# A change to a kernel

A Trainium2 kernel in Tile for eight cores. Each change is traced through the code before it is run; then its result is given, and at the end why.

## The inputs

From the reference program:

~~~python
kernel_name = 'mk_seq_preln_d1_jaxref_r8_f7ae14'
_drawn_inputs = setup_float32
def setup_float32(seed: int=0):
    np.random.seed(seed)
    _w = jnp.asarray
    def _L0_attn_setup():
        import jax, jax.numpy as jnp
        import numpy as np
        DIM = 128
        HEADS = 16
        NEG = 10000000000.0
        def split_heads(v, heads):
            b, s, d = v.shape
            hd = d // heads
            v = v.reshape(b, s, hd, heads)
            return jnp.transpose(v, (0, 3, 1, 2))
        def merge_heads(v):
            b, h, s, hd = v.shape
            v = jnp.transpose(v, (0, 2, 3, 1))
            return v.reshape(b, s, h * hd)
        key = jax.random.key(0)
        kx, kq, kk, kv, ko = jax.random.split(key, 5)
        x = jax.random.normal(kx, (2, 256, DIM), dtype=jnp.float32)
        qw = 0.05 * jax.random.normal(kq, (DIM, DIM), dtype=jnp.float32)
        kw = 0.05 * jax.random.normal(kk, (DIM, DIM), dtype=jnp.float32)
        vw = 0.05 * jax.random.normal(kv, (DIM, DIM), dtype=jnp.float32)
        ow = 0.05 * jax.random.normal(ko, (DIM, DIM), dtype=jnp.float32)
        return {'x': x, 'qw': qw, 'kw': kw, 'vw': vw, 'ow': ow}
    _L0_attn_in = _L0_attn_setup()
    def _L0_ffn_setup():
        import jax, jax.numpy as jnp
        import numpy as np
        D_MODEL, D_FF, N_EXPERTS, TOP_K = (128, 512, 8, 2)
        B, S = (2, 256)
        key = jax.random.key(0)
        ks = jax.random.split(key, 7)
        scale = 0.02
        return {'x': jax.random.normal(ks[0], (B, S, D_MODEL), dtype=jnp.float32), 'W1': jax.random.normal(ks[1], (N_EXPERTS, D_MODEL, D_FF), dtype=jnp.float32) * scale, 'b1': jnp.zeros((N_EXPERTS, D_FF), dtype=jnp.float32), 'W2': jax.random.normal(ks[2], (N_EXPERTS, D_FF, D_MODEL), dtype=jnp.float32) * scale, 'b2': jnp.zeros((N_EXPERTS, D_MODEL), dtype=jnp.float32), 'Wg': jax.random.normal(ks[3], (D_MODEL, N_EXPERTS), dtype=jnp.float32) * scale, 'bg': jnp.zeros((N_EXPERTS,), dtype=jnp.float32)}
    _L0_ffn_in = _L0_ffn_setup()
    _d = {'L0_attn_x': _L0_attn_in['x'], 'L0_attn_qw': _L0_attn_in['qw'], 'L0_attn_kw': _L0_attn_in['kw'], 'L0_attn_vw': _L0_attn_in['vw'], 'L0_attn_ow': _L0_attn_in['ow'], 'L0_ffn_W1': _L0_ffn_in['W1'], 'L0_ffn_b1': _L0_ffn_in['b1'], 'L0_ffn_W2': _L0_ffn_in['W2'], 'L0_ffn_b2': _L0_ffn_in['b2'], 'L0_ffn_Wg': _L0_ffn_in['Wg'], 'L0_ffn_bg': _L0_ffn_in['bg']}
    _x0 = _d['L0_attn_x']
    _d['L0_attn_x'] = jax.random.normal(jax.random.fold_in(jax.random.key(0), 1), (4, 512, 128), dtype=_x0.dtype)
    del _x0
    return _d
def setup_float32(seed=0):
    import zlib
    import numpy as np
    out = dict(_drawn_inputs(seed))
    spreads = {'L0_ffn_b1': (0.0, 0.461), 'L0_ffn_b2': (0.0, 0.1), 'L0_ffn_bg': (0.0, 0.1)}
    factors = {'L0_attn_qw': 8.0, 'L0_attn_kw': 8.0}
    for name, (base, spread) in spreads.items():
        noise = np.random.default_rng([zlib.crc32(name.encode()), seed]).standard_normal(out[name].shape)
        drawn = base * np.exp(spread * noise) if base else spread * noise
        out[name] = jnp.asarray(drawn.astype(out[name].dtype))
    for name, factor in factors.items():
        out[name] = (out[name] * factor).astype(out[name].dtype)
    return out
def setup_inputs():
    return {k: jnp.asarray(v).astype(jnp.bfloat16) for k, v in setup_float32(0).items()}
~~~

## The kernel

This version passes the check below.

~~~python
import contextlib
import numpy as np
import ml_dtypes
import concourse.bass as bass
from concourse import mybir
from concourse.libnrt import (
    PhysicalAddress,
    get_dma_mask_from_physical,
    logical_to_physical_core_id,
)
BF = mybir.dt.bfloat16
F32 = mybir.dt.float32
AF = mybir.ActivationFunctionType
OP = mybir.AluOpType
ET = mybir.EngineType
H, HD, E = 16, 8, 8
EPS = 1e-5
def bc(ap, dim, n):
    shape = list(ap.shape)
    shape[dim] = n
    return ap.broadcast_to(shape)
def input_shard_spec():
    return {"L0_attn_x": (("core_a", "core_b"), None, None)}
def _masks():
    m = np.zeros((2, 128, 64), dtype=np.float32)
    pk = np.arange(64)[:, None]
    pq = np.arange(64)[None, :]
    for own in range(2):
        for kp in range(2):
            keep = (2 * pk + kp) <= (2 * pq + own)
            m[own, kp * 64 : (kp + 1) * 64] = np.where(keep, 3.0e38, 0.0)
    return m
def _masks_1():
    m = np.zeros((2, 128, 3, 32), dtype=np.float32)
    row = np.arange(128)[:, None]
    pk, kp = row // 64 * 32 + row % 32, row // 32 % 2
    pq = np.arange(32)[None, :]
    for own in range(2):
        up = np.where(2 * pk + kp <= 2 * (32 + pq) + own, 3.0e38, 0.0)
        lo = np.where(2 * (row % 32) + kp <= 2 * pq + own, 3.0e38, 0.0)
        m[own, :, 0], m[own, :, 1], m[own, :, 2] = up, up, lo
    return np.concatenate([_masks(), m.reshape(2, 128, 96)], axis=2).astype(ml_dtypes.bfloat16)
def _masks_q():
    m = np.zeros((2, 128, 2, 2, 128), dtype=np.float32)
    pq = np.arange(128)[:, None]
    k = np.arange(128)[None, :]
    order = ((k % 64, k // 64), (k // 64 * 32 + k % 32, k // 32 % 2))
    for own in range(2):
        for j, (pk, kp) in enumerate(order):
            for b in range(2):
                keep = 2 * (64 * b + pk) + kp <= 2 * pq + own
                m[own, :, j, b] = np.where(keep, 3.0e38, -3.0e38)
    return m.astype(ml_dtypes.bfloat16)
LO, HI = 1.0e-30, 1.0e30
def _head_mask():
    s = 1.0 / np.sqrt(np.float32(128.0))
    r = np.arange(128)
    m = np.zeros((128, 4), dtype=np.float32)
    m[r, (r % 32) // 8] = s
    return m
def kernel(tc, ins, outs):
    nc = tc.nc
    x = ins["L0_attn_x"]
    out = outs[0]
    mask_d = nc.inline_tensor(_masks_1(), name="mask_c")
    maskq_d = nc.inline_tensor(_masks_q(), name="maskq_c")
    ident_d = nc.inline_tensor(np.eye(128, dtype=np.float32).astype(ml_dtypes.bfloat16), name="ident_c")
    cst = np.zeros((128, 24), dtype=np.float32)
    cst[:, 0:8] = -np.arange(8, dtype=np.float32) * 2.0 ** -21
    cst[:, 8:16] = np.where(np.arange(8) % 2 == 0, 1.0, 0.5)
    cst[:, 16:20] = _head_mask()
    cst[:, 21] = np.e
    cst[0:8, 20] = np.where(np.arange(8) % 2 == 0, 1.0, 2.0)
    cst_d = nc.inline_tensor(cst, name="const_c")
    zero_d = nc.inline_tensor(np.zeros((1, 4104), dtype=ml_dtypes.bfloat16), name="zero_c")
    with contextlib.ExitStack() as es:
        sb = es.enter_context(tc.sbuf_pool(name="sb", bufs=1))
        ps = es.enter_context(tc.psum_pool(name="ps", bufs=3))
        pm = es.enter_context(tc.psum_pool(name="pm", bufs=2))
        _body(tc, nc, ins, x, out, (mask_d, maskq_d), ident_d, cst_d, zero_d, es, sb, ps, pm)
def _body(tc, nc, ins, x, out, masks_d, ident_d, cst_d, zero_d, es, sb, ps, pm):
    es.enter_context(tc.manual_schedule(engines={ET.PE, ET.Activation, ET.DVE, ET.Pool, ET.SP}))
    mask_d, maskq_d = masks_d
    V_, S_, G_, T_, Y_ = nc.vector, nc.scalar, nc.gpsimd, nc.tensor, nc.sync
    turn = [0]
    def stile(shape, dt, name):
        turn[0] += 1
        return ps.tile(shape, dt, name=name, offset=4096 * ((turn[0] - 1) % 3), bufs=1)
    x_all = [sb.tile([128, 2, 128], BF, name=f"x_all{j}") for j in range(2)]
    xv = x[0].rearrange("(j p r) d -> j p r d", j=2, p=128, r=2)
    wk = sb.tile([128, 128], BF, name="wk")
    wq = sb.tile([128, 128], BF, name="wq")
    wv = sb.tile([128, 128], BF, name="wv")
    wo = sb.tile([128, 128], BF, name="wo")
    ident = sb.tile([128, 128], BF, name="ident")
    cg = sb.tile([128, 24], F32, name="cg")
    mask = sb.tile([128, 160], BF, name="mask")
    maskq = sb.tile([128, 2, 256], BF, name="maskq")
    x_own = sb.tile([128, 2, 128], BF, name="x_own")
    w1 = sb.tile([128, E, 512], BF, name="w1")
    w1b = sb.tile([128, E, 512], BF, name="w1b")
    wg = sb.tile([128, 8], BF, name="wg")
    wgb = sb.tile([128, 8], BF, name="wgb")
    w2 = sb.tile([128, E, 4, 128], BF, name="w2")
    b2 = sb.tile([128, E, 128], BF, name="b2")
    b2o = sb.tile([128, 128], BF, name="b2o")
    b2x = sb.tile([128, 4, 128], BF, name="b2x")
    w1v = ins["L0_ffn_W1"][:, :, :].rearrange("e d f -> d e f")
    hm = cg[:, 16:20]
    Y_.dma_start(out=x_all[0][:], in_=xv[0])
    S_.dma_start(out=x_all[1][:], in_=xv[1])
    G_.dma_start(out=ident[:], in_=ident_d[:])
    Y_.dma_start(out=wk[:], in_=ins["L0_attn_kw"][:, :])
    S_.dma_start(out=wq[:], in_=ins["L0_attn_qw"][:, :])
    G_.dma_start(out=cg[:], in_=cst_d[:])
    S_.preload_act_table_set("natural_log_exp_and_others")
    par = T_.partition_id() % 2
    Y_.dma_start(out=wv[:], in_=ins["L0_attn_vw"][:, :])
    G_.dma_start(out=wg[1:128, :], in_=ins["L0_ffn_Wg"][1:128, :])
    G_.dma_start(out=wg[0:1, :], in_=ins["L0_ffn_bg"][:].rearrange("(o e) -> o e", o=1))
    G_.memset(wgb[0:1, :], 0.0)
    G_.dma_start(out=wgb[1:128, :], in_=bc(ins["L0_ffn_Wg"][0:1, :], 0, 127))
    par_s = Y_.partition_id() % 2
    Y_.dma_start(out=mask[:], in_=mask_d[bass.ds(par_s, 1)].rearrange("o p q -> (o p) q"))
    xo = x[0].rearrange("(j p r) d -> r p j d", j=2, p=128, r=2)
    def big(hlf):
        e4 = slice(1 - hlf, 8, 2)
        Y_.dma_start(out=w1[1:128, e4, :], in_=w1v[1:128, e4, :])
        Y_.dma_start(out=w1b[1:128, e4, :], in_=bc(w1v[0:1, e4, :], 0, 127))
    def late_loads():
        Y_.dma_start(out=b2[0:1], in_=ins["L0_ffn_b2"][:, :].rearrange("(o e) d -> o e d", o=1))
        Y_.dma_start(out=w1[0:1, :, :], in_=ins["L0_ffn_b1"][:, :].rearrange("(o e) f -> o e f", o=1))
        Y_.dma_start(out=w1b[0:1, :, :], in_=zero_d[:, 0:4096].rearrange("o (e f) -> o e f", e=8))
        big(0)
        Y_.dma_start(out=b2p[0:8, :], in_=ins["L0_ffn_b2"][:, :])
        Y_.dma_start(out=x_own[:], in_=xo[bass.ds(par_s, 1)].rearrange("o p j d -> (o p) j d"))
        Y_.dma_start(out=wo[:], in_=ins["L0_attn_ow"][:, :])
        big(1)
        Y_.dma_start(out=w2[:], in_=ins["L0_ffn_W2"][:, :, :].rearrange("e (p f) d -> p e f d", f=4))
        Y_.dma_start(out=maskq[:], in_=maskq_d[bass.ds(par_s, 1)].rearrange("o q j b k -> (o q) j (b k)"))
    warm = sb.tile([128, 512], BF, name="warm")
    KT = sb.tile([128, 4, 128], BF, name="KT")
    combz = sb.tile([128, 128], BF, name="combz")
    combb = sb.tile([128, 128], BF, name="combb")
    b2p = sb.tile([128, 128], BF, name="b2p")
    x1b = sb.tile([128, 128], F32, name="x1b")
    V = sb.tile([128, 4, H, 9], BF, name="V")
    P0 = [sb.tile([128, 4, 256], BF, name=f"P0_{r}") for r in range(4)]
    P1 = [sb.tile([128, 2, 448], BF, name=f"P1_{r}") for r in range(8)]
    D1 = [sb.tile([128, 2, 320], BF, name=f"D1_{r}") for r in range(4)]
    KX = sb.tile([128, 2, 2, 128], BF, name="KX")
    VX = sb.tile([128, 4, 4, 18], BF, name="VX")
    G = sb.tile([128, 4, 2, 2, 128], BF, name="G")
    xn2 = [sb.tile([128, 128], BF, name=f"xn2_{j}") for j in range(2)]
    ones = sb.tile([128, 128], BF, name="ones")
    epsc = sb.tile([128, 1], F32, name="epsc")
    mh = sb.tile([128, 1], F32, name="mh")
    V_.memset(warm[:], 0.0)
    V_.memset(epsc[:], EPS)
    V_.memset(mh[:], -0.5)
    wps = stile([128, 2, 512], F32, "wps")
    def dummy(n, cols=512):
        for _ in range(n):
            T_.matmul(wps[:, 0, 0:cols], warm[:, 0:128], warm[:, 0:cols], start=True, stop=True)
    dummy(5)
    for t in P0:
        V_.memset(t[:, :, 0:64], 0.0)
    for t in P1:
        V_.memset(t[:, :, 0:32], 0.0)
    V_.memset(V[:, :, :, 8:9], 1.0)
    for j in range(2):
        V_.memset(xn2[j][:, 0:1], 1.0)
    V_.memset(b2[:], 0.0)
    V_.memset(ones[:], 1.0)
    V_.memset(b2p[:], 0.0)
    late_loads()
    xT = sb.tile([128, 4, 128], BF, name="xT")
    Qx = [sb.tile([128, 4, 128], BF, name=f"Qx{j}") for j in range(2)]
    wq_p = sb.tile([128, 128], BF, name="wqp")
    wk_p = sb.tile([128, 128], BF, name="wkp")
    wv_p = wv[:].rearrange("k (d h) -> k h d", h=H)
    mv = [sb.tile([128, 2, 2], F32, name=f"mv{j}") for j in range(2)]
    rs = [sb.tile([128, 2, 1], F32, name=f"rs{j}") for j in range(2)]
    xn = [sb.tile([128, 2, 128], BF, name=f"xn{j}") for j in range(2)]
    def stats(j):
        st = sb.tile([128, 2, 6], F32, name=f"st{j}")
        for r in range(2):
            V_.bn_stats(st[:, r, :], x_all[j][:, r, :])
        for r in range(2):
            V_.bn_aggr(mv[j][:, r, :], st[:, r, :])
        for r in (slice(0, 1), slice(1, 2)) if j == 0 else (slice(0, 2),):
            S_.activation(rs[j][:, r], mv[j][:, r, 1:2], AF.Ln, bias=epsc[:], scale=1.0)
        for r in (slice(0, 1), slice(1, 2)) if j == 0 else (slice(0, 2),):
            S_.activation(rs[j][:, r], rs[j][:, r], AF.Exp, scale=-0.5)
    def norm(j, r, eng=V_):
        eng.tensor_scalar(xn[j][:, r, :], x_all[j][:, r, :], mv[j][:, r, 0:1], rs[j][:, r, :], OP.subtract, OP.mult)
    def trans(j):
        pt_ = stile([128, 2048], BF, "pt")
        pt = pt_[:, 0:256].rearrange("p (r q) -> p r q", r=2)
        for r in range(2):
            T_.transpose(pt[:, r, :], xn[j][:, r, :], ident[:])
        return pt
    def xt_evac(pt):
        V_.tensor_copy(
            xT[:, 2:4, :].rearrange("d b (h r q) -> d r (b h) q", h=2, r=2),
            pt.rearrange("d r (c q) -> d r c q", c=4),
        )
    def kq_mm(j):
        if j == 0:
            pq = pm.tile([128, 512], F32, name="pq", tag="m")[:]
            pk = pm.tile([128, 512], F32, name="pk", tag="m")[:]
        else:
            pkq = pm.tile([128, 512], F32, name="pkq", tag="m")
            pk, pq = pkq[:, 0:256], pkq[:, 256:384]
        if j == 0:
            own = xT[:, 0:2, bass.ds(par * 64, 64)]
        else:
            own = xT[:, 2:4, :].rearrange("d b (h w) -> d (b h) w", h=2)[:, :, bass.ds(par * 32, 32)]
        T_.matmul(pq[:, 0:128], wq_p[:], own)
        T_.matmul(pk[:, 0:256], wk_p[:], xT[:, 2 * j : 2 * j + 2, :])
        return pk, pq
    def k_evac(eng, j, pk):
        eng(KT[:, 2 * j : 2 * j + 2, :], pk[:, 0:256].rearrange("p (b k) -> p b k", b=2))
    def q_evac(j, pq, i0, n):
        V_.tensor_tensor(
            Qx[j][:, i0 : i0 + n, :],
            bc(pq[:, 0:128].unsqueeze(1), 1, n),
            bc(hm[:, i0 : i0 + n].unsqueeze(2), 2, 128),
            OP.mult,
        )
    def v_mm(j):
        pv = pm.tile([128, 4, 128], F32, name="pv", tag="m")
        for b in range(2):
            T_.matmul(pv[:, b, :], xT[:, 2 * j + b, :], wv_p)
        if j:
            for b in range(2):
                T_.matmul(pv[:, 2 + b, :], xT[:].rearrange("d b k -> d (b k)")[:, 128 * b + 192 : 128 * b + 320], wv_p)
        return pv
    def v_evac(j, pv):
        V_.tensor_copy(
            V[:, 2 * j : 2 * j + 2, :, 0:8].rearrange("k b h d -> k (b h) d"),
            pv[:, 0:2, :].rearrange("k b (h d) -> k (b h) d", d=8),
        )
    def vx_evac(pv, n):
        k = slice(64 * n, 64 * n + 64)
        V_.tensor_copy(
            VX[k, :, :, 9 * n : 9 * n + 8],
            pv[k, 2 * n : 2 * n + 2, :].rearrange("k b (c n i d) -> k (b c) n i d", c=2, n=2, d=8)[:, :, n],
        )
    def kx():
        for g in range(4):
            k = slice(32 * g, 32 * g + 32)
            V_.tensor_copy(KX[k, g // 2, :, 64 * (g % 2) : 64 * (g % 2) + 64], KT[k, 2:4, 0:64])
    attn = [sb.tile([128, 128], BF, name=f"attn{j}") for j in range(2)]
    rounds = [(0, gp, ip) for ip in range(2) for gp in range(2)] + [(1, gp, i) for i in range(4) for gp in range(2)]
    O = [None, None]
    m1 = mask[:, 0:64].unsqueeze(1)
    mU = mask[:, 64:96].unsqueeze(1)
    mBP = mask[:, 96:160].rearrange("k (s q) -> k s q", s=2).unsqueeze(1)
    def S1(dst, g, i, j, blk, q0):
        T_.matmul(
            dst,
            KT[32 * g : 32 * g + 32, blk, :],
            Qx[j][32 * g : 32 * g + 32, i, q0:128],
            start=True,
            stop=True,
            skip_group_check=True,
        )
    def S_tiles(warmup):
        s = [stile([128, 2, 512], F32, "s") for _ in range(2)]
        for _ in range(warmup):
            T_.matmul(s[0][:, 0, :], warm[:, 0:128], warm[:], start=True, stop=True, skip_group_check=True)
        return s
    def S(r, s=None):
        j, _, ip = rounds[r]
        s = s or S_tiles(0)
        if j == 0:
            for i2 in range(2):
                for blk, c0, q0, n in ((0, 64, 0, 128), (1, 0, 64, 64)):
                    for g in range(4):
                        c = 192 * i2 + c0
                        S1(s[g // 2][:, g % 2, c : c + n], g, 2 * ip + i2, 0, blk, q0)
        else:
            for blk, c0, q0, n in ((2, 0, 32, 96), (0, 96, 0, 128), (1, 224, 0, 128), (3, 352, 96, 32)):
                for g in range(4):
                    S1(s[g // 2][:, g % 2, c0 : c0 + n], g, ip, 1, blk, q0)
            for c in range(2):
                for b in range(2):
                    T_.matmul(s[c][:, b, 384:416], KX[:, c, b, :], Qx[1][:, ip, 64 * b : 64 * b + 32],
                              start=True, stop=True, skip_group_check=True)
        return s
    def ex(r, s):
        j = rounds[r][0]
        if j == 0:
            S_.activation(
                P0[r][:].rearrange("k (g i) c -> k g i c", g=2)[:, :, :, 64:256],
                s[:, :, 0:384].rearrange("k g (i c) -> k g i c", i=2),
                AF.Exp,
            )
        else:
            S_.activation(P1[r - 4][:, :, 32:448], s[:, :, 0:416], AF.Exp)
    def mk(r):
        if r < 4:
            dv = P0[r][:, :, 64:192].rearrange("k h (s q) -> k h s q", s=2)
            V_.tensor_tensor(dv, dv, bc(bc(m1.unsqueeze(1), 1, 4), 2, 2), OP.min)
        else:
            t, d = P1[r - 4], D1[r % 4]
            V_.tensor_tensor(
                d[:, :, 96:288].rearrange("k n (s q) -> k n s q", s=2)[:, :, :, 0:32],
                t[:, :, 384:448].rearrange("k n (s q) -> k n s q", s=2),
                bc(mBP, 1, 2),
                OP.min,
            )
            V_.tensor_tensor(t[:, :, 32:64], t[:, :, 32:64], bc(mU, 1, 2), OP.min)
    O_bank = []
    def o_new():
        O_bank.append(pm.tile([128, 512], F32, name="O", tag="m"))
        return O_bank[-1][:, 0 : 9 * H].rearrange("q (h d) -> q h d", h=H)
    def keep_warm(n):
        for _ in range(n):
            T_.matmul(O_bank[-1][:, 144:512], warm[:, 0:128], warm[:, 144:512], start=True, stop=True,
                      skip_group_check=True)
    def PV(r):
        j, gp, ip = rounds[r]
        if O[j] is None:
            O[j] = o_new()
        if j == 0:
            todo = [((2 * gp + gg) * 4 + 2 * ip + i2, P0[r][:, gg * 2 + i2, :], ((0, 128), (1, 0)))
                    for gg in range(2) for i2 in range(2)]
        else:
            d = D1[r % 4]
            todo = []
            for gg in range(2):
                t = P1[r - 4][:, gg]
                for n, (blk, st) in enumerate(
                    ((0, t[:, 128:256]), (1, t[:, 256:384]), (3, d[:, gg, 0:128]), (2, t[:, 0:128]))
                ):
                    hh = (2 * gp + gg) * 4 + ip
                    T_.matmul(O[1][:, hh, :], st, V[:, blk, hh, :], start=(n == 0 and gg == 0), stop=False,
                              skip_group_check=True)
            for b in range(2):
                hh = 8 * gp + ip
                T_.matmul(O[1][:, hh : hh + 5 : 4, :], d[:, b, 192 - 64 * b : 320 - 64 * b], VX[:, 2 * b + gp, ip, :],
                          start=False, stop=(b == 1), skip_group_check=True)
        for hh, p, blks in todo:
            for n, (blk, c) in enumerate(blks):
                T_.matmul(O[j][:, hh, :], p[:, c : c + 128], V[:, blk, hh, :],
                          start=(n == 0), stop=(n == len(blks) - 1))
    rc = [sb.tile([128, H, 1], F32, name=f"rc{j}") for j in range(2)]
    def fin_a(j):
        V_.reciprocal(rc[j][:], O[j][:, :, 8:9])
    def fin_b(j):
        V_.tensor_tensor(
            attn[j][:].rearrange("q (d h) -> q h d", h=H), O[j][:, :, 0:8], bc(rc[j][:], 2, 8), OP.mult
        )
    x1 = [sb.tile([128, 128], F32, name=f"x1_{j}") for j in range(2)]
    xn2T = [sb.tile([128, 128], BF, name=f"xn2T{j}") for j in range(2)]
    comb = [sb.tile([128, 8], F32, name=f"comb{j}") for j in range(2)]
    atS = [sb.tile([128, 128], BF, name=f"atS{j}") for j in range(2)]
    mv2 = [sb.tile([128, 2], F32, name=f"mv2{j}") for j in range(2)]
    rs2 = [sb.tile([128, 1], F32, name=f"rs2{j}") for j in range(2)]
    def small(j, shape, dt, name):
        return pm.tile(shape, dt, name=name, tag="m")
    def mid_t(j, warmup=0):
        at = small(j, [128, 512], BF, "at")
        for n in range(warmup):
            T_.transpose(at[:, 128 + 128 * n : 256 + 128 * n], warm[:, 0:128], ident[:])
        T_.transpose(at[:, 0:128], attn[j][:], ident[:])
        return lambda: V_.tensor_copy(atS[j][:], at[:, 0:128])
    pos = [None, None]
    def mid_p(j):
        pos[j] = small(j, [128, 512], F32, "po")
        T_.matmul(pos[j][:, 0:128], atS[j][:], wo[:])
    st2 = [sb.tile([128, 6], F32, name=f"st2{j}") for j in range(2)]
    def mid_o1(j):
        V_.tensor_tensor(x1[j][:], pos[j][:, 0:128], x_own[:, j, :], OP.add)
        V_.bn_stats(st2[j][:], x1[j][:])
    def mid_o2(j):
        V_.bn_aggr(mv2[j][:], st2[j][:])
        V_.tensor_scalar(rs2[j][:], mv2[j][:, 1:2], EPS, None, OP.add)
        if not j:
            mid_r(j)
    def mid_o_gate():
        gate_wc(0)
        V_.tensor_tensor(x1[1][:], pos[1][:, 0:128], x_own[:, 1, :], OP.add)
        gate_wc(1)
        V_.bn_stats(st2[1][:], x1[1][:])
        gate_wc(2)
        V_.bn_aggr(mv2[1][:], st2[1][:])
        V_.tensor_scalar(rs2[1][:], mv2[1][:, 1:2], EPS, None, OP.add)
        gate_wc(3)
        gate_wc(4)
        gate_wc(5)
    def mid_o(j):
        mid_o1(j)
        mid_o2(j)
    def mid_r(j):
        G_.tensor_tensor(rs2[j][:], rs2[j][:], mh[:], OP.pow)
    def mid_n(j):
        V_.tensor_scalar(xn2[j][:, 1:128], x1[j][:, 1:128], mv2[j][:, 0:1], rs2[j][:], OP.subtract, OP.mult)
    xts = [None, None]
    def mid_xt(j, bank=None):
        if bank is None:
            xts[j] = small(j, [128, 128], BF, "xt")
        else:
            xts[j] = ps.tile([128, 128], BF, name="xtb", offset=2048 * bank, bufs=1)
        T_.transpose(xts[j][:], xn2[j][:], ident[:])
    def mid_xe(j):
        V_.tensor_copy(xn2T[j][:], xts[j][:])
    def mid_x(j):
        mid_xt(j)
        mid_xe(j)
    L = [sb.tile([128, 8], F32, name=f"L{j}") for j in range(2)]
    t8 = [sb.tile([128, 8], F32, name=f"t8{j}") for j in range(2)]
    gb = [sb.tile([128, 1], F32, name=f"gb{j}") for j in range(2)]
    th = [sb.tile([128, 8], F32, name=f"th{j}") for j in range(2)]
    gps = [None, None]
    def gate_mm(j, dst=None):
        gps[j] = small(j, [128, 40], F32, "gp") if dst is None else dst
        T_.matmul(gps[j][:, 0:8], xn2T[j][:], wg[:])
    def gate_l(j):
        V_.tensor_tensor(L[j][:], gps[j][:, 0:8], cg[:, 0:8], OP.add)
    def gate_a(j):
        V_.max(t8[j][:], L[j][:])
        G_.tensor_scalar(gb[j][:], t8[j][:, 0:1], t8[j][:, 1:2], -0.5, OP.add, OP.mult)
    def gate_t(j):
        S_.activation(th[j][:], L[j][:], AF.Tanh, bias=gb[j][:], scale=1.0)
    cT = sb.tile([128, 128], BF, name="cT")
    cZ = sb.tile([128, 128], BF, name="cZ")
    cmb = [sb.tile([128, 8], F32, name=f"cm{j}") for j in range(2)]
    def gate_c(j, doubled):
        c = cmb[j]
        G_.tensor_scalar(c[:], L[j][:], t8[j][:, 1:2], 0.5, OP.is_ge, OP.mult)
        if doubled:
            G_.tensor_tensor(c[:], c[:], cg[:, 8:16], OP.mult)
    def gate_u(j):
        u = sb.tile([128, 8], F32, name=f"cu{j}")
        G_.tensor_scalar(u[:], th[j][:], 1.0, None, OP.add)
        G_.tensor_tensor(comb[j][:], u[:], cmb[j][:], OP.mult)
        if j:
            G_.tensor_tensor(combb[:, 0:8], u[:], cmb[j][:], OP.mult)
    gs = sb.tile([128, 1], F32, name="gs")
    ge = sb.tile([128, 2], F32, name="ge")
    gw = sb.tile([128, 2], F32, name="gw")
    gab = sb.tile([128, 2, 8], F32, name="gab")
    def gate_w():
        V_.max(t8[0][:], L[0][:])
        V_.tensor_tensor(ge[:, 0:1], t8[0][:, 1:2], t8[0][:, 0:1], OP.subtract)
        G_.tensor_tensor(ge[:, 1:2], cg[:, 21:22], ge[:, 0:1], OP.pow)
    def gate_wc(step):
        if step == 0:
            V_.tensor_scalar(gs[:], ge[:, 1:2], 1.0, None, OP.add)
        elif step == 1:
            V_.reciprocal(gw[:, 0:1], gs[:])
        elif step == 2:
            V_.tensor_tensor(gw[:, 1:2], ge[:, 1:2], gw[:, 0:1], OP.mult)
        elif step < 5:
            n = step - 3
            V_.tensor_scalar(gab[:, n], L[0][:], t8[0][:, n : n + 1], gw[:, n : n + 1], OP.is_ge, OP.mult)
        else:
            V_.tensor_tensor(combz[:, 0:8], gab[:, 0], gab[:, 1], OP.max)
            V_.tensor_tensor(comb[0][:], gab[:, 0], gab[:, 1], OP.max)
    def gate_b(j, doubled):
        gate_c(j, doubled)
        gate_u(j)
    ok = [sb.tile([128, 2, H], BF, name=f"ok{j}") for j in range(2)]
    okc = sb.tile([128, 2 * H], BF, name="okc")
    cnt = sb.tile([1, 1], mybir.dt.int32, name="cnt")
    def ok_rows(j):
        r = rc[j][:].rearrange("q h o -> q (h o)")
        G_.tensor_scalar(ok[j][:, 0], r, 1.0 / HI, None, OP.is_gt)
        G_.tensor_scalar(ok[j][:, 1], r, 1.0 / LO, None, OP.is_lt)
        G_.tensor_tensor(okc[:, j * H : (j + 1) * H], ok[j][:, 0], ok[j][:, 1], OP.mult)
    def ok_count(dst):
        T_.matmul(dst, ones[:], okc[:], start=True, stop=True, skip_group_check=True)
    def ok_sum(dst):
        with nc.allow_low_precision(reason="a count of at most 4096"):
            V_.reduce_sum(out=cnt[:], in_=dst, axis=mybir.AxisListType.X)
    def load_ok(engines):
        return nc.values_load(
            cnt[0:1, 0:1], engines=engines, skip_runtime_bounds_check_because="it is only compared, never an address"
        )
    def attn_max(j):
        O[j] = o_new()
        nb = 2 + 2 * j
        for hh in range(H):
            g, i = hh // 4, hh % 4
            sq = stile([128, 2, 512], F32, "sq")[:, 0, 0 : nb * 128]
            T_.matmul(sq, Qx[j][32 * g : 32 * g + 32, i, :], KT[32 * g : 32 * g + 32, 0:nb, :])
            sm = sb.tile([128, 512], F32, name="sm", tag="sm", bufs=2)[:, 0 : nb * 128]
            n0 = 256 * j
            if j:
                V_.tensor_copy(sm[:, 0:n0], sq[:, 0:n0])
            V_.tensor_tensor(sm[:, n0 : n0 + 256], sq[:, n0 : n0 + 256], maskq[:, j], OP.min)
            mx = sb.tile([128, 1], F32, name="mx", tag="mx", bufs=2)
            V_.reduce_max(out=mx[:], in_=sm, axis=mybir.AxisListType.X)
            V_.tensor_scalar(mx[:], mx[:], -1.0, None, OP.mult)
            pr = sb.tile([128, 512], BF, name="pr", tag="pr", bufs=2)
            S_.activation(pr[:, 0 : nb * 128], sm, AF.Exp, bias=mx[:])
            pT = stile([128, 2048], BF, "pT")
            for b in range(nb):
                T_.transpose(pT[:, b * 128 : (b + 1) * 128], pr[:, b * 128 : (b + 1) * 128], ident[:])
            pS = sb.tile([128, 512], BF, name="pS", tag="pS", bufs=2)
            V_.tensor_copy(pS[:, 0 : nb * 128], pT[:, 0 : nb * 128])
            for b in range(nb):
                T_.matmul(O[j][:, hh, :], pS[:, b * 128 : (b + 1) * 128], V[:, b, hh, :],
                          start=(b == 0), stop=(b == nb - 1))
    res = [sb.tile([128, 128], BF, name=f"res{j}") for j in range(2)]
    def h_new():
        return stile([128, 2, 4, 128], F32, "h")
    def h1_mm(j, h, ei, e):
        for f in range(4):
            T_.matmul(h[:, ei, f, :], w1[:, e, f::4], xn2T[j][:])
    def h_mm(j, es_):
        h = h_new()
        for ei, e in enumerate(es_):
            h1_mm(j, h, ei, e)
        return h
    def gelu(h, k, n):
        a = sb.tile([128, n, 4, 128], BF, name="ag", tag=f"ag{n}", bufs=6)
        S_.activation(a[:], h[:, k : k + n], AF.Gelu)
        return a
    def silu_t(h):
        a = sb.tile([128, 2, 4, 128], BF, name="at", tag="at", bufs=2)
        S_.activation(a[:], h[:], AF.Silu)
        return a
    def tanh(h, k):
        t = sb.tile([128, 4, 128], BF, name="t", tag="t", bufs=4)
        S_.activation(t[:], h[:, k], AF.Tanh, scale=0.5)
        return t
    def silu(t, h, k):
        a = sb.tile([128, 4, 128], BF, name="as", tag="as", bufs=8)
        V_.scalar_tensor_tensor(a[:], t[:], 1.0, h[:, k], OP.add, OP.mult)
        return a
    def y_new(bank=None):
        if bank is None:
            return pm.tile([128, 4, 128], F32, name="y", tag="m")
        return ps.tile([128, 4, 128], F32, name="yb", offset=2048 * bank, bufs=1)
    def y_bank(j, es_, doubled=False, bank=None, bias=True):
        y = y_new(bank)
        if bias:
            y_b2(j, y, es_, 0, doubled)
        return y
    def y_b2(j, y, es_, k, doubled=False):
        n = len(es_)
        b = b2x[:, es_[0] // 2 : es_[0] // 2 + n, :] if doubled else b2[:, es_[0] : es_[-1] + 1 : 2, :]
        T_.matmul(y[:, k : k + n, :], xn2T[j][:], b, start=True, stop=False, skip_group_check=True)
    def y_mm(y, a, e, start=False):
        for f in range(4):
            T_.matmul(y, a[:, f, :], w2[:, e, f, :], start=(start and f == 0), stop=(f == 3), skip_group_check=True)
    def y_acc(j, y, k, e, src, dst):
        if src is None:
            V_.tensor_scalar(dst[:], y[:, k, :], comb[j][:, e : e + 1], None, OP.mult)
        else:
            V_.scalar_tensor_tensor(dst[:], y[:, k, :], comb[j][:, e : e + 1], src[:], OP.mult, OP.add)
    prods = []
    def y_prod(j, y, es_):
        p = sb.tile([128, 4, 128], F32, name=f"p{len(prods)}")
        st = es_[1] - es_[0]
        cm = comb[j][:, es_[0] : es_[-1] + 1 : st]
        V_.tensor_tensor(p[:], y[:], bc(cm.unsqueeze(2), 2, 128), OP.mult)
        prods.append(p)
        return p
    def y_prod_act(j, y, es_):
        p = sb.tile([128, 4, 128], F32, name=f"p{len(prods)}")
        for k, e in enumerate(es_):
            S_.activation(p[:, k], y[:, k], AF.Copy, scale=comb[j][:, e : e + 1])
        prods.append(p)
        return p
    def p0_add(a, b):
        G_.tensor_tensor(a, a, b, OP.add)
    def wsub(e, eng=G_):
        eng.tensor_tensor(w1[:, e, :], w1[:, e, :], w1b[:, e, :], OP.subtract)
    stats(0)
    G_.tensor_copy(wk_p[:].rearrange("k (h d) -> k h d", h=H), wk[:].rearrange("k (d h) -> k h d", h=H))
    G_.tensor_copy(wq_p[:].rearrange("k (h d) -> k h d", h=H), wq[:].rearrange("k (d h) -> k h d", h=H))
    G_.memset(KX[:], 0.0)
    G_.memset(G[:].bitcast(F32), 0.0)
    G_.memset(VX[:], 0.0)
    G_.memset(VX[0:64, :, :, 8:9], 1.0)
    G_.memset(VX[64:128, :, :, 17:18], 1.0)
    for t in D1:
        G_.memset(t[:].bitcast(F32), 0.0)
    G_.memset(b2o[:], 0.0)
    G_.memset(combb[:], 0.0)
    G_.memset(combz[:], 0.0)
    cc = es.enter_context(tc.collective(replica_groups=[list(range(8))], shared_outs=[G[:]], sems=2))
    G_.tensor_tensor(wg[:], wg[:], wgb[:], OP.subtract)
    for e in (1, 3, 5):
        wsub(e)
    stats(1)
    norm(0, 0)
    norm(0, 1)
    pt0 = [pm.tile([128, 1024], BF, name="pt0", tag="m")[:, 0:128], stile([128, 2048], BF, "pt0")[:, 0:128]]
    for r in range(2):
        T_.transpose(pt0[r], xn[0][:, r, :], ident[:])
    norm(1, 0)
    for r, copy in ((0, S_.copy), (1, V_.tensor_copy)):
        copy(xT[:, 0:2, 64 * r : 64 * r + 64], pt0[r].rearrange("d (b q) -> d b q", b=2))
    dummy(1)
    pk0, pq0 = kq_mm(0)
    norm(1, 1)
    k_evac(S_.copy, 0, pk0)
    q_evac(0, pq0, 0, 1)
    q_evac(0, pq0, 1, 1)
    pt1 = trans(1)
    s = {}
    dummy(1)
    s[0], s[1] = S(0)
    xt_evac(pt1)
    pv0 = v_mm(0)
    q_evac(0, pq0, 2, 2)
    ex(0, s[0])
    v_evac(0, pv0)
    pk1, pq1 = kq_mm(1)
    mk(0)
    ex(1, s[1])
    s[2], s[3] = S(2)
    O[0] = o_new()
    keep_warm(2)
    PV(0)
    keep_warm(3)
    k_evac(V_.tensor_copy, 1, pk1)
    q_evac(1, pq1, 0, 2)
    kx()
    ex(2, s[2])
    ex(3, s[3])
    s[4], s[5] = S(4)
    mk(1)
    PV(1)
    keep_warm(1)
    mk(2)
    PV(2)
    mk(3)
    PV(3)
    q_evac(1, pq1, 2, 2)
    ex(4, s[4])
    s[6], s[7] = S(6)
    pv1 = v_mm(1)
    fin_a(0)
    fin_b(0)
    e_at = mid_t(0)
    e_at()
    v_evac(1, pv1)
    vx_evac(pv1, 0)
    ex(5, s[5])
    ex(6, s[6])
    s8 = S_tiles(1)
    mid_p(0)
    s[8], s[9] = S(8, s8)
    mid_o1(0)
    vx_evac(pv1, 1)
    mk(4)
    mid_o2(0)
    ex(7, s[7])
    ex(8, s[8])
    s[10], s[11] = S(10)
    PV(4)
    mk(5)
    PV(5)
    mk(6)
    PV(6)
    wsub(7)
    wsub(0)
    wsub(2)
    mk(7)
    mid_n(0)
    mid_xt(0)
    PV(7)
    mk(8)
    ex(9, s[9])
    mid_xe(0)
    PV(8)
    mk(9)
    V_.tensor_scalar(b2o[0:8], b2p[0:8], cg[0:8, 20:21], None, OP.mult)
    gate_mm(0)
    hA = h_new()
    h1_mm(0, hA, 0, 1)
    PV(9)
    h1_mm(0, hA, 1, 3)
    ex(10, s[10])
    mk(10)
    PV(10)
    ex(11, s[11])
    mk(11)
    PV(11)
    wsub(4, V_)
    wsub(6, V_)
    hB = h_mm(0, (5, 7))
    fin_a(1)
    gate_l(0)
    fin_b(1)
    gate_w()
    a13 = silu_t(hA)
    e_at = mid_t(1)
    hC = h_new()
    h1_mm(0, hC, 0, 0)
    e_at()
    a57 = silu_t(hB)
    mid_p(1)
    h1_mm(0, hC, 1, 2)
    y0a = y_bank(0, (1, 3, 5, 7), bias=False)
    y_mm(y0a[:, 0], a13[:, 0], 1, True)
    y_mm(y0a[:, 1], a13[:, 1], 3, True)
    mid_o_gate()
    mid_r(1)
    ok_rows(0)
    ok_rows(1)
    hD = h_mm(0, (4, 6))
    a0 = gelu(hC, 0, 1)
    a2 = gelu(hC, 1, 1)
    y_mm(y0a[:, 2], a57[:, 0], 5, True)
    y_mm(y0a[:, 3], a57[:, 1], 7, True)
    T_.matmul(pos[1][:, 128:256], combz[:], ident[:], start=True, stop=True, skip_group_check=True)
    mid_n(1)
    V_.tensor_copy(cZ[:], pos[1][:, 128:256])
    a46 = gelu(hD, 0, 2)
    mid_xt(1, 2)
    mid_xe(1)
    y0b = y_bank(0, (0, 2, 4, 6), bank=3, bias=False)
    y_mm(y0b[:, 0], a0[:, 0], 0, True)
    T_.matmul(pos[1][:, 256:384], cZ[:], b2p[:], start=True, stop=True, skip_group_check=True)
    gate_mm(1, pos[1][:, 384:424])
    p0a = y_prod(0, y0a, (1, 3, 5, 7))
    gate_l(1)
    V_.tensor_tensor(x1b[:], pos[1][:, 256:384], x1[0][:], OP.add)
    def h1(e, bank):
        h = ps.tile([128, 1, 4, 128], F32, name=f"h{e}", offset=2048 * bank, bufs=1)
        h1_mm(1, h, 0, e)
        return h
    p0b = sb.tile([128, 4, 128], F32, name="p0b")
    def prod2(y, k, e0):
        cm = comb[0][:, e0 : e0 + 3 : 2]
        V_.tensor_tensor(p0b[:, k : k + 2], y[:, k : k + 2], bc(cm.unsqueeze(2), 2, 128), OP.mult)
    def y_pair(y, e0):
        p = sb.tile([128, 2, 128], BF, name=f"pp{e0}")
        cm = comb[1][:, e0 : e0 + 3 : 2]
        V_.tensor_tensor(p[:], y[:, 0:2], bc(cm.unsqueeze(2), 2, 128), OP.mult)
        return p
    def y_one(y, e, eng):
        p = sb.tile([128, 1, 128], BF, name=f"po{e}")
        c = comb[1][:, e : e + 1]
        if eng is S_:
            S_.activation(p[:, 0], y, AF.Copy, scale=c)
        else:
            V_.tensor_scalar(p[:, 0], y, c, None, OP.mult)
        return p
    h = {}
    h[1] = h1(1, 2)
    h[3] = h1(3, 4)
    t1 = tanh(h[1], 0)
    y_mm(y0b[:, 1], a2[:, 0], 2, True)
    h[5] = h1(5, 5)
    h[7] = h1(7, 0)
    p0_add(p0a[:, 0:2], p0a[:, 2:4])
    gate_a(1)
    ok_count(gps[1][:, 8:40])
    prod2(y0b, 0, 0)
    gate_c(1, True)
    t3 = tanh(h[3], 0)
    gate_t(1)
    a1 = silu(t1, h[1], 0)
    t5 = tanh(h[5], 0)
    t7 = tanh(h[7], 0)
    p0_add(p0a[:, 0], x1b[:])
    gate_u(1)
    p0_add(p0a[:, 0:2], p0b[:, 0:2])
    h[0] = h1(0, 1)
    y_mm(y0b[:, 2], a46[:, 0], 4, True)
    y_mm(y0b[:, 3], a46[:, 1], 6, True)
    a3 = silu(t3, h[3], 0)
    prod2(y0b, 2, 4)
    ok_sum(gps[1][0:1, 8:40])
    p0_add(p0a[:, 0:2], p0b[:, 2:4])
    G_.tensor_tensor(res[0][:], p0a[:, 0], p0a[:, 1], OP.add)
    h[2] = h1(2, 2)
    a5 = silu(t5, h[5], 0)
    g0 = gelu(h[0], 0, 1)
    y13 = y_bank(1, (1, 3), bias=False)
    y_mm(y13[:, 0], a1, 1, True)
    h[4] = h1(4, 4)
    y_mm(y13[:, 1], a3, 3, True)
    h[6] = h1(6, 3)
    R = small(1, [128, 512], F32, "R")
    def r_sum(p, first, last):
        m = p.shape[1]
        for n in range(m):
            T_.matmul(R[:, 0:128], ident[:], p[:, n], start=(first and n == 0), stop=(last and n == m - 1),
                      skip_group_check=True)
    T_.matmul(R[:, 128:256], combb[:], ident[:], start=True, stop=True, skip_group_check=True)
    a7 = silu(t7, h[7], 0)
    g2 = gelu(h[2], 0, 1)
    g4 = gelu(h[4], 0, 1)
    g6 = gelu(h[6], 0, 1)
    V_.tensor_copy(cT[:], R[:, 128:256])
    p13 = y_pair(y13, 1)
    y02 = y_bank(1, (0, 2), bank=1, bias=False)
    y5 = y_bank(1, (5,), bank=5, bias=False)
    y7 = y_bank(1, (7,), bank=0, bias=False)
    y_mm(y02[:, 0], g0[:, 0], 0, True)
    y_mm(y5[:, 0], a5, 5, True)
    y_mm(y02[:, 1], g2[:, 0], 2, True)
    y_mm(y7[:, 0], a7, 7, True)
    p02 = y_pair(y02, 0)
    p5 = y_one(y5[:, 0], 5, V_)
    p7 = y_one(y7[:, 0], 7, S_)
    y4 = y_bank(1, (4,), bank=2, bias=False)
    y_mm(y4[:, 0], g4[:, 0], 4, True)
    T_.matmul(R[:, 0:128], cT[:], b2o[:], start=True, stop=False, skip_group_check=True)
    y6 = y_bank(1, (6,), bank=4, bias=False)
    y_mm(y6[:, 0], g6[:, 0], 6, True)
    p4 = y_one(y4[:, 0], 4, S_)
    r_sum(p13, False, False)
    r_sum(p02, False, False)
    r_sum(p7, False, False)
    r_sum(p5, False, False)
    r_sum(p4, False, True)
    cA = sb.tile([128, 128], F32, name="cA")
    n_ok = load_ok([ET.PE, ET.Activation, ET.DVE, ET.Pool])
    y_acc(1, y6, 0, 6, x1[1], cA)
    V_.tensor_tensor(res[1][:], R[:, 0:128], cA[:], OP.add)
    with tc.If(n_ok < 4096, preferred_fallthrough_block=False):
        wf = small(0, [128, 512], F32, "wf")
        for _ in range(12):
            T_.matmul(wf[:], warm[:, 0:128], warm[:])
        V_.memset(b2x[:], 0.0)
        V_.tensor_scalar(b2x[0:1], b2[0:1, 1::2, :], 2.0, None, OP.mult)
        for j in range(2):
            attn_max(j)
            fin_a(j)
            fin_b(j)
        for j in range(2):
            mid_t(j)()
            mid_p(j)
            mid_o(j)
            if j:
                mid_r(j)
            mid_n(j)
            mid_x(j)
            gate_mm(j)
            gate_l(j)
            gate_a(j)
            gate_t(j)
            gate_b(j, True)
            acc = x1[j]
            for ep in range(4):
                es_ = (ep // 2 * 4 + ep % 2, ep // 2 * 4 + ep % 2 + 2)
                h = h_mm(j, es_)
                if es_[0] % 2:
                    a = [silu(tanh(h, k), h, k)[:] for k in range(2)]
                else:
                    ag = gelu(h, 0, 2)
                    a = [ag[:, k] for k in range(2)]
                y = y_bank(j, es_, es_[0] % 2 == 1)
                for k in range(2):
                    y_mm(y[:, k], a[k], es_[k])
                for k in range(2):
                    d = sb.tile([128, 128], F32, name="fa", tag="fa", bufs=3)
                    y_acc(j, y, k, es_[k], acc, d)
                    acc = d
            G_.tensor_copy(res[j][:], acc[:])
    for arm in tc.SwitchCoreId([ET.Pool], n=512):
        rank = arm.logical % 8
        tgt = logical_to_physical_core_id(arm.logical - rank, arm.node_id_4, trn_type="TRN2")
        dmask = get_dma_mask_from_physical(arm.pa.phys, tgt)
        engs = [k for k in range(16) if dmask >> k & 1][:8]
        dmask = sum(1 << k for k in engs)
        pa = PhysicalAddress.from_phys(tgt, node_id=arm.node_id_4)
        for j in range(2):
            cc.remote_dma(
                G[:, rank // 2, j, rank % 2, :],
                res[j][:],
                remote_sem=cc.sems[j],
                pid=pa.pnc,
                routing_id=pa.rid,
                dma_engine_mask=dmask,
            )
        if rank == 0:
            for j in range(2):
                cc.wait_inc(cc.sems[j], 64, acquire=[G[:, :, j, :, :]])
    ov = out[:, :, :].rearrange("b (j p r) d -> j p b r d", j=2, p=128, r=2)
    for j in range(2):
        Y_.dma_start(out=ov[j], in_=G[:, :, j, :, :])
~~~

## The check

Each version is built for the chip and then run in the instruction-level simulator with its race detector on. The run must end, and the outputs must be finite and agree with the reference within bounds. A version can fail by a data race, a semaphore race, a deadlock, NaN or inf, wrong values, a read of memory that it has not written, or a refusal by the build. The simulator fills memory that was never written with NaN and refuses most reads of bytes that still belong to an earlier tile. Tile gives a tile its slot at its first write; tiles of one tag take their slots in the order in which the code first writes them, while other ready work may be reordered; a deadlock over slots is found when the kernel is built.

## Change 1, to the kernel above

~~~diff
--- before.py
+++ after.py
@@ -217,7 +217,12 @@
         else:
             own = xT[:, 2:4, :].rearrange("d b (h w) -> d (b h) w", h=2)[:, :, bass.ds(par * 32, 32)]
         T_.matmul(pq[:, 0:128], wq_p[:], own)
-        T_.matmul(pk[:, 0:256], wk_p[:], xT[:, 2 * j : 2 * j + 2, :])
+        if j == 0:
+            pk = [pk, ps.tile([128, 512], F32, name="pk1", offset=2048, bufs=1)[:]]
+            for b in range(2):
+                T_.matmul(pk[b][:, 0:128], wk_p[:], xT[:, b, :])
+        else:
+            T_.matmul(pk[:, 0:256], wk_p[:], xT[:, 2 * j : 2 * j + 2, :])
         return pk, pq
     def k_evac(eng, j, pk):
         eng(KT[:, 2 * j : 2 * j + 2, :], pk[:, 0:256].rearrange("p (b k) -> p b k", b=2))
@@ -275,8 +280,8 @@
         j, _, ip = rounds[r]
         s = s or S_tiles(0)
         if j == 0:
-            for i2 in range(2):
-                for blk, c0, q0, n in ((0, 64, 0, 128), (1, 0, 64, 64)):
+            for blk, c0, q0, n in ((0, 64, 0, 128), (1, 0, 64, 64)):
+                for i2 in range(2):
                     for g in range(4):
                         c = 192 * i2 + c0
                         S1(s[g // 2][:, g % 2, c : c + n], g, 2 * ip + i2, 0, blk, q0)
@@ -600,7 +605,8 @@
     dummy(1)
     pk0, pq0 = kq_mm(0)
     norm(1, 1)
-    k_evac(S_.copy, 0, pk0)
+    for b in range(2):
+        S_.copy(KT[:, b, :], pk0[b][:, 0:128])
     q_evac(0, pq0, 0, 1)
     q_evac(0, pq0, 1, 1)
     pt1 = trans(1)
~~~

### Trace

1. The diff, in order.
- `kq_mm`, for `j == 0`: `pk` becomes a list of the old `pm` tile and a new tile `pk1`, `ps.tile([128, 512], F32, name="pk1", offset=2048, bufs=1)`. One K matmul of 256 columns becomes two of 128, one per tile. For `j == 1` the old matmul stays.
- `S`, for `j == 0`: the loops over `blk` and `i2` are swapped. Tiles and columns are the same.
- Call site: `k_evac(S_.copy, 0, pk0)` becomes two `S_.copy` calls, into `KT[:, 0, :]` and `KT[:, 1, :]`.

2. K matmul shapes. `wk_p[:]` is [128, 128] and `xT[:, b, :]` is [128, 128], so each product is 128 by 128 F32 and fills 512 bytes of a 2 KiB bank. Both are written in full before any read. The default `start`/`stop` is the one the old matmul relied on, and each group is a single matmul in its own bank. `pk[0]` is the `pm` tile, `pk[1]` is `pk1`. The operands are legal.

3. The evacuation. `S_.copy(KT[:, b, :], pk0[b][:, 0:128])` for b = 0 reads the `pm` bank, and for b = 1 reads `pk1`; together they write `KT[:, 0:2, :]`, the same bytes as before. ScalarE may read PSUM and write bf16 to SBUF. `k_evac` with `j == 1` still receives `pk1` of the call site (the `pkq[:, 0:256]` slice), not a list: `pk1, pq1 = kq_mm(1)` is a Python name at body level, distinct from the tile name. This closes.

4. The loop swap. Old order for `i2 = 0`: (blk 0, cols 64 to 192), (blk 1, cols 0 to 64); then `i2 = 1` with cols 256 to 384 and 192 to 256. New order: 64 to 192, 256 to 384, 0 to 64, 192 to 256. The ranges are disjoint and together fill 0 to 384 of each bank. Every matmul has `start=True, stop=True`, so nothing accumulates. By the Trainium skill's PSUM page, a `first_mm` clears bits and not data, so the earlier columns survive. For different `g` the row groups differ: g = 0 and g = 1 write banks `s[0][:, 0]` and `s[0][:, 1]`, g = 2 and g = 3 those of `s[1]`. One row group still goes to one bank, so consecutive matmuls of different row groups never share a bank. `ex` reads the whole 0:384. This closes.

5. Where `pk1` lies. `stile` places tiles at `4096 * ((turn - 1) % 3)`. The turns so far:
- turn 1: `wps`, [128, 2, 512] F32 = 4096 bytes at offset 0, bytes 0 to 4095;
- turn 2: the second `pt0`, 4096 bytes at offset 4096;
- turn 3: `pt` in `trans(1)`, at offset 8192;
- turns 4 and 5: the tiles of `S(0)`, at 0 and 4096.

`pk1` takes [128, 512] F32 = 2048 bytes at offset 2048, bytes 2048 to 4095. That is the upper half of `wps`. It does not meet `pt0` or `pt`.

6. Is `wps` finished when `pk1` is first written? The body's order is:
- `dummy(5)` early, then the `pt0` transposes, then `dummy(1)`;
- `pk0, pq0 = kq_mm(0)`, which writes `pk1`;
- `norm(1, 1)`, the copies, `q_evac` twice, `pt1 = trans(1)`;
- `dummy(1)`;
- `s[0], s[1] = S(0)`.

`dummy` does `T_.matmul(wps[:, 0, 0:cols], ...)`. So the last `dummy(1)` accesses `wps` after `pk1`'s first write in the code. `wps` is live across it.

7. Do the bytes actually touched matter? The dummies write `wps[:, 0]` only, bytes 0 to 2047, bank 0; `pk1` is bank 1. Physically nothing is overwritten. But ownership goes by tile: `wps` was declared with both halves, and its release depends on all its accessors, the last `dummy(1)` among them. A tile gets its slot at its first write, so `pk1` needs bytes 2048 to 4095 from a tile that has not been released.

8. Can the order bend so that the last dummy runs first? `es.enter_context(tc.manual_schedule(engines={ET.PE, ...}))` includes PE, so PE's instructions stay as written. Both the matmul into `pk1` and the last `dummy(1)` are PE instructions:
- the matmul into `pk1` waits for the release of `wps`;
- the release of `wps` waits for the last `dummy(1)`;
- the last `dummy(1)` stands behind the matmul into `pk1` on PE.

Besides the queue, `trans(1)` and `dummy(1)` come after `kq_mm(0)` on PE in any case. The cycle holds with one engine alone, on every schedule.

9. Is there a similar overlap in the untouched lines that shows such use to be harmless? Candidates are the explicit offsets: `xtb` at bank 2, `yb` at bank 3, `h1` at bank 0, 1, 2, 4 and 5.
- `h[1]` at bank 2 follows `mid_xe(1)`, the last read of `xtb`.
- `h[7]` at bank 0 and `h[0]` at bank 1 follow `gelu(hC, ...)`-style reads of the earlier `h` tiles, all written before them in the code.
- `h[6]` at bank 3 follows `prod2(y0b, 2, 4)`, the last read of `y0b`.
- The first `S(0)` tile at offset 0 follows the last `dummy(1)`, so `wps` has no later accessor there.

In each of these the earlier tile has no access after the new tile's first write. The new tile is the only one placed on a tile with a later access.

10. The tile after `pk1`: `S(0)`'s turn 4 covers 0 to 4095 and would need both `wps` and `pk1` released. `pk1`'s last read is the second `S_.copy`, which precedes `S(0)` and does not depend on it. This place alone would close.

11. Weighing. The loop swap, shapes, operands and K evacuation all hold. The one fault is the placement of `pk1` on a live `wps`: a self-wait of PE over a slot, certain on any schedule and found when the build allocates slots. If ownership were tracked by touched bytes instead, banks 0 and 1 would not collide and the values would be right, which leaves a small chance of passing. The forecast is a deadlock over the slot.

Verdict before the run: it deadlocks (chance of passing: 8 in 100).

### Result

The version deadlocked.

~~~text
concourse.bass_interp.DeadlockException: Deadlock detected!
Tile pk1_312 (needed by I-314, InstMatmult from kernel.py::223) is waiting for a slot of tag 'offset=2048 bytes=2048 bufs=1 align_bytes=32' of pool 'ps' (bufs=1); live tiles on the bytes of that tag's free slots: wps_175.
If tiles on the same bytes must be live at the same time, give one of them other bytes, for example with offset= or a larger ring window.
Core 0, ins I-317, InstTensorCopy from kernel.py::609 deadlocked waiting for instruction I-314, InstMatmult from kernel.py::223 to complete in instruction I-317
Core 0, ins I-321, InstMatmult from kernel.py::201 deadlocked waiting for instruction I-314, InstMatmult from kernel.py::223 to start in instruction I-321
Core 0, ins I-322, InstMatmult from kernel.py::201 deadlocked waiting for instruction I-321, InstMatmult from kernel.py::201 to start in instruction I-322
Core 0, ins I-323, InstMatmult from kernel.py::164 deadlocked waiting for instruction I-322, InstMatmult from kernel.py::201 to start in instruction I-323
Core 0, ins I-326, InstMatmult from kernel.py::266 deadlocked waiting for instruction I-323, InstMatmult from kernel.py::164 to start in instruction I-326
Core 0, ins I-326, InstMatmult from kernel.py::266 deadlocked waiting for instruction I-314, InstMatmult from kernel.py::223 to start in instruction I-326
Core 0, ins I-327, InstMatmult from kernel.py::266 deadlocked waiting for instruction I-326, InstMatmult from kernel.py::266 to start in instruction I-327
Core 0, ins I-328, InstMatmult from kernel.py::266 deadlocked waiting for instruction I-327, InstMatmult from kernel.py::266 to start in instruction I-328
Core 0, ins I-330, InstMatmult from kernel.py::266 deadlocked waiting for instruction I-326, InstMatmult from kernels/tile
~~~

## Trying a fix

Steps 6 to 8 found it: `pk1_312` (I-314) waits for live `wps_175`, and `dummy(1)`, I-323, stands behind I-314. `pk1` needs a bank off `wps`, `pt` and `S(0)`'s tiles. Halving `pt` frees offset 10240, so block 0 scores need not wait for block 1's copy.

~~~diff
--- before.py
+++ after.py
@@ -196,5 +196,5 @@
         eng.tensor_scalar(xn[j][:, r, :], x_all[j][:, r, :], mv[j][:, r, 0:1], rs[j][:, r, :], OP.subtract, OP.mult)
     def trans(j):
-        pt_ = stile([128, 2048], BF, "pt")
+        pt_ = stile([128, 1024], BF, "pt")
         pt = pt_[:, 0:256].rearrange("p (r q) -> p r q", r=2)
         for r in range(2):
@@ -219,5 +219,5 @@
         T_.matmul(pq[:, 0:128], wq_p[:], own)
         if j == 0:
-            pk = [pk, ps.tile([128, 512], F32, name="pk1", offset=2048, bufs=1)[:]]
+            pk = [pk, ps.tile([128, 512], F32, name="pk1", offset=10240, bufs=1)[:]]
             for b in range(2):
                 T_.matmul(pk[b][:, 0:128], wk_p[:], xT[:, b, :])
~~~

Bytes 10240 to 12287 have no earlier tile when `pk1` is written, and `pt` now ends at 10239. The next tile there is `S(2)`'s first, after the copy in the code, so no wait runs backwards. The space total stays at 12288 bytes. `pt` uses only 512 of its 2048 bytes. The remaining risk is a second fault that the deadlock hid, in the split evacuation or the swapped loops; the trace closes both, so passing is likely. Chance of passing: 93 in 100.

The patched version passed the check.

The run confirms that the slot cycle is gone and that the split evacuation and swapped loops hold; it was not run on a chip. The patch cures the fault and gives up no part of the change. The slot rule asks only that `pk1` lie off `wps`, so "needs" in the try says too much: on bytes of `pt` or of `S(0)`'s tiles, their first writes would wait for the second `S_.copy`, which depends on neither, so no cycle would form. Keeping `pt` at its old size was not run. Another place would be `wps` cut to one bank with `pk1` kept at `offset=2048`, but `S(0)`'s first tile would then wait for block 1's copy.

## Why change 1 failed

A tile owns all its declared bytes until its last accessor, written or not: the message calls `wps` "live" on the bytes of `pk1`'s slot, though `dummy` writes just `wps[:, 0, 0:cols]`. Before the change no tile was placed on the bytes of `wps` between its first write and the last `dummy(1)`: the one K matmul of `kq_mm(0)` wrote a `pm` tile, and the next `ps` tile at offset 0 was `S(0)`'s first.

On a chip. The build stops while the instructions are being ordered, so no program exists and nothing reaches a chip.

The trace in hindsight. Step 8 decided it. Its "Besides the queue" is false: no data passes from the `pk1` matmul to `trans(1)` or `dummy(1)`, so only PE's kept order puts them behind it. Steps 5 to 7 hold when recounted.

Step 9 is false in its lists. "`yb` at bank 3" leaves out banks 0, 1, 2, 4 and 5, which later `y_bank` calls use. "`h1` at bank 0, 1, 2, 4 and 5" omits `h1(6, 3)`. Its "`gelu(hC, ...)`-style reads" for banks 0 and 1 can only mean `gelu(hD, 0, 2)`: `hC` is turn 18, offset 8192, while those banks hold `hD`, turn 19.

Step 11's doubt about ownership by touched bytes is settled: the untouched half of `wps` still blocked `pk1`. In the patched version `pk1` lies off `wps`, and the check passes.

To carry over. When a change places a tile by explicit `offset=`, list every earlier-written tile whose declared bytes it overlaps and check that no access of such a tile has to wait for the new tile's first write, for example behind it in an engine's kept order, through data or for another slot; bytes never touched still count as owned.
